# A change to a kernel

A Trainium2 kernel in Tile for eight cores. Each change is traced through the code before it is run; then its result is given, and at the end why.

## The reference

~~~python
import numpy as np
import jax
import jax.numpy as jnp
def _softmax(x, axis=-1):
    return jax.nn.softmax(x, axis=axis)
def _gelu(x):
    return jax.nn.gelu(x, approximate=True)
def _silu(x):
    return jax.nn.silu(x)
def _sigmoid(x):
    return jax.nn.sigmoid(x)
def _layernorm(x, axis=-1, eps=1e-5):
    m = jnp.mean(x, axis=axis, keepdims=True)
    v = jnp.var(x, axis=axis, keepdims=True)
    return (x - m) / jnp.sqrt(v + eps)
def _scatter_add(tgt, idx, src, axis=0):
    return tgt.at[idx].add(src)
def _segment_sum(src, seg, n):
    return jax.ops.segment_sum(src, seg, n)
kernel_name = 'mk_conv_seq_d2_conv_nchw256_8c8d96'
def setup_float32(seed: int = 0):
    np.random.seed(seed)
    _w = jnp.asarray
    def _rec_inputs():
        import jax
        import jax.numpy as jnp
        _gk = jax.random.key(0)
        x = -0.0002928 + 1 * jax.random.normal(jax.random.fold_in(_gk, 1), (4, 256, 64, 64), jnp.float32)
        return x
    x = _rec_inputs()
    def _L0_conv_setup():
        import jax, jax.numpy as jnp
        import numpy as np
        from jax import lax
        B, C, H, W = (4, 256, 64, 64)
        DN = ('NCHW', 'OIHW', 'NCHW')
        key = jax.random.key(0)
        k1, k2, k3, k4, k5 = jax.random.split(key, 5)
        x = jax.random.normal(k1, (B, C, H, W), dtype=jnp.float32)
        w1 = jax.random.normal(k2, (128, C, 7, 7), dtype=jnp.float32) * 0.02
        b1 = jax.random.normal(k3, (128,), dtype=jnp.float32) * 0.02
        w2 = jax.random.normal(k4, (49, 128, 1, 1), dtype=jnp.float32) * 0.02
        b2 = jax.random.normal(k5, (49,), dtype=jnp.float32) * 0.02
        return {'x': x, 'w1': w1, 'b1': b1, 'w2': w2, 'b2': b2}
    _L0_conv_all = _L0_conv_setup()
    _L0_conv_in = {k: v for k, v in _L0_conv_all.items() if k in ('w1', 'b1', 'w2', 'b2', )}
    del _L0_conv_all
    def _L1_conv_setup():
        import jax, jax.numpy as jnp
        import numpy as np
        EPS = 1e-05
        def _conv(x, w, stride=1, pad=0):
            return jax.lax.conv_general_dilated(x, w, window_strides=(stride, stride), padding=[(pad, pad), (pad, pad)], dimension_numbers=('NCHW', 'OIHW', 'NCHW'))
        def _bn_train(x, gamma, beta):
            mean = x.mean(axis=(0, 2, 3), keepdims=True)
            var = x.var(axis=(0, 2, 3), keepdims=True)
            xn = (x - mean) * jax.lax.rsqrt(var + EPS)
            return gamma[None, :, None, None] * xn + beta[None, :, None, None]
        key = jax.random.key(0)
        ks = jax.random.split(key, 4)
        N, Cin, H, W = (32, 256, 56, 56)
        mid = 64
        return {'x': jax.random.normal(ks[0], (N, Cin, H, W), jnp.float32), 'w1': jax.random.normal(ks[1], (mid, Cin, 1, 1), jnp.float32), 'g1': jnp.ones((mid,), jnp.float32), 'b1': jnp.zeros((mid,), jnp.float32), 'w2': jax.random.normal(ks[2], (mid, mid, 3, 3), jnp.float32), 'g2': jnp.ones((mid,), jnp.float32), 'b2': jnp.zeros((mid,), jnp.float32), 'w3': jax.random.normal(ks[3], (4 * mid, mid, 1, 1), jnp.float32), 'g3': jnp.ones((4 * mid,), jnp.float32), 'b3': jnp.zeros((4 * mid,), jnp.float32)}
    _L1_conv_all = _L1_conv_setup()
    _L1_conv_in = {k: v for k, v in _L1_conv_all.items() if k in ('w1', 'g1', 'b1', 'w2', 'g2', 'b2', 'w3', 'g3', 'b3', )}
    del _L1_conv_all
    return {
        "x": x,
        "L0_conv_w1": _L0_conv_in["w1"],
        "L0_conv_b1": _L0_conv_in["b1"],
        "L0_conv_w2": _L0_conv_in["w2"],
        "L0_conv_b2": _L0_conv_in["b2"],
        "L1_conv_w1": _L1_conv_in["w1"],
        "L1_conv_g1": _L1_conv_in["g1"],
        "L1_conv_b1": _L1_conv_in["b1"],
        "L1_conv_w2": _L1_conv_in["w2"],
        "L1_conv_g2": _L1_conv_in["g2"],
        "L1_conv_b2": _L1_conv_in["b2"],
        "L1_conv_w3": _L1_conv_in["w3"],
        "L1_conv_g3": _L1_conv_in["g3"],
        "L1_conv_b3": _L1_conv_in["b3"],
    }
def reference_float32(x, L0_conv_w1, L0_conv_b1, L0_conv_w2, L0_conv_b2, L1_conv_w1, L1_conv_g1, L1_conv_b1, L1_conv_w2, L1_conv_g2, L1_conv_b2, L1_conv_w3, L1_conv_g3, L1_conv_b3):
    import jax
    import jax.numpy as jnp
    def _L0_conv_ref(x, w1, b1, w2, b2):
        import jax, jax.numpy as jnp
        import numpy as np
        from jax import lax
        B, C, H, W = (4, 256, 64, 64)
        DN = ('NCHW', 'OIHW', 'NCHW')
        k = lax.conv_general_dilated(x, w1, window_strides=(1, 1), padding=[(6, 6), (6, 6)], rhs_dilation=(2, 2), dimension_numbers=DN) + b1[None, :, None, None]
        k = lax.conv_general_dilated(k, w2, window_strides=(1, 1), padding=[(0, 0), (0, 0)], dimension_numbers=DN) + b2[None, :, None, None]
        attn = jax.nn.softmax(k, axis=1)
        xp = jnp.pad(x, ((0, 0), (0, 0), (6, 6), (6, 6)))
        shifts = jnp.stack([xp[:, :, 2 * u:2 * u + x.shape[2], 2 * v:2 * v + x.shape[3]] for u in range(7) for v in range(7)], axis=1)
        return jnp.einsum('bkchw,bkhw->bchw', shifts, attn)
    def _L1_conv_ref(x, w1, g1, b1, w2, g2, b2, w3, g3, b3):
        import jax, jax.numpy as jnp
        import numpy as np
        EPS = 1e-05
        def _conv(x, w, stride=1, pad=0):
            return jax.lax.conv_general_dilated(x, w, window_strides=(stride, stride), padding=[(pad, pad), (pad, pad)], dimension_numbers=('NCHW', 'OIHW', 'NCHW'))
        def _bn_train(x, gamma, beta):
            mean = x.mean(axis=(0, 2, 3), keepdims=True)
            var = x.var(axis=(0, 2, 3), keepdims=True)
            xn = (x - mean) * jax.lax.rsqrt(var + EPS)
            return gamma[None, :, None, None] * xn + beta[None, :, None, None]
        residual = x
        h = jax.nn.relu(_bn_train(_conv(x, w1, 1, 0), g1, b1))
        h = jax.nn.relu(_bn_train(_conv(h, w2, 1, 1), g2, b2))
        h = _bn_train(_conv(h, w3, 1, 0), g3, b3)
        return jax.nn.relu(h + residual)
    def _gn(v, G=32, eps=1e-5):
        B_, C_, H_, W_ = v.shape
        g = v.reshape(B_, G, C_ // G, H_, W_)
        m = jnp.mean(g, axis=(2, 3, 4), keepdims=True)
        s = jnp.var(g, axis=(2, 3, 4), keepdims=True)
        return ((g - m) / jnp.sqrt(s + eps)).reshape(v.shape)
    def _ln_c(v, eps=1e-6):
        m = jnp.mean(v, axis=1, keepdims=True)
        s = jnp.var(v, axis=1, keepdims=True)
        return (v - m) / jnp.sqrt(s + eps)
    def _ln_t(v, eps=1e-5):
        m = jnp.mean(v, axis=-1, keepdims=True)
        s = jnp.var(v, axis=-1, keepdims=True)
        return (v - m) / jnp.sqrt(s + eps)
    def _to_tokens(v):
        B_, C_, H_, W_ = v.shape
        return v.reshape(B_, C_, H_ * W_).transpose(0, 2, 1)
    def _from_tokens(t, like):
        B_, C_, H_, W_ = like.shape
        return t.transpose(0, 2, 1).reshape(B_, C_, H_, W_)
    x = _L0_conv_ref(x, L0_conv_w1, L0_conv_b1, L0_conv_w2, L0_conv_b2)
    x = _L1_conv_ref(x, L1_conv_w1, L1_conv_g1, L1_conv_b1, L1_conv_w2, L1_conv_g2, L1_conv_b2, L1_conv_w3, L1_conv_g3, L1_conv_b3)
    return x
_drawn_inputs = setup_float32
def setup_float32(seed=0):
    import zlib
    import numpy as np
    out = dict(_drawn_inputs(seed))
    spreads = {'L1_conv_g1': (1.0, 0.2),
     'L1_conv_b1': (0.0, 0.1),
     'L1_conv_g2': (1.0, 0.2),
     'L1_conv_b2': (0.0, 0.1),
     'L1_conv_g3': (1.0, 0.2),
     'L1_conv_b3': (0.0, 0.1)}
    factors = {'L0_conv_b1': 8.0}
    for name, (base, spread) in spreads.items():
        noise = np.random.default_rng([zlib.crc32(name.encode()), seed]).standard_normal(out[name].shape)
        drawn = base * np.exp(spread * noise) if base else spread * noise
        out[name] = jnp.asarray(drawn.astype(out[name].dtype))
    for name, factor in factors.items():
        out[name] = (out[name] * factor).astype(out[name].dtype)
    return out
def setup_inputs():
    return {k: jnp.asarray(v).astype(jnp.bfloat16) for k, v in setup_float32(0).items()}
def reference(**inputs):
    out = reference_float32(**{k: v.astype(jnp.float32) for k, v in inputs.items()})
    return jax.tree.map(lambda v: v.astype(jnp.bfloat16), out)
~~~

## The kernel

This version passes the check below. Parts that the changes do not touch are left out, as marked.

~~~python
from contextlib import ExitStack
import ml_dtypes
import numpy as np
from concourse import bass, mybir
from concourse.kernels.custom_comms.operand import get_peer_info
from concourse.libnrt import ArmIdentity
BF = mybir.dt.bfloat16
F32 = mybir.dt.float32
ALU = mybir.AluOpType
ACT = mybir.ActivationFunctionType
ET = mybir.EngineType
AX = mybir.AxisListType
EPS = 1e-5
PAIRS = [((1, 1), (1, 2)), ((2, 1), (2, 2)), ((1, 3), (2, 3)), ((3, 1), (3, 2)), ((3, 3),)]
NT = {1: 4, 2: 4, 3: 3}
BOTH, TOP, BOT = 0, 1, 2
PHASE = {
    (0, 0): [(0, BOTH), (1, BOTH)],
    (0, 1): [(0, BOT), (1, BOT), (2, BOTH)],
    (1, 0): [(1, BOTH), (3, BOTH)],
    (1, 1): [(1, BOT), (2, BOT), (3, BOT), (4, BOTH)],
}
def input_shard_spec():
    return {"x": (("core_a", "core_b"), None, None, None)}
def _consts():
    bf = ml_dtypes.bfloat16
# ... lines 27 to 45 left out
    f2 = np.tile(np.eye(64, dtype=np.float32), (2, 2))
# ... lines 47 to 50 left out
    for r in range(8):
        for m in range(2):
            n = 1 / 8 if m == 0 else 1 / 16384
            sel3[4 * r + 2 * m, 3 * m], sel3[4 * r + 2 * m, 3 * m + 1] = n, -n
            sel3[4 * r + 2 * m + 1, 3 * m + 2] = n
# ... lines 56 to 58 left out
    hm[1, :64, 1] = 0
    return cb, cf, zsel[:49].reshape(49, -1).astype(bf), hm
def kernel(tc, ins, outs):
    nc = tc.nc
    out = outs[0]
    es = ExitStack()
    cb_np, cf_np, z_np, hm_np = _consts()
    cb_d = nc.inline_tensor(cb_np, name="cbf")
    cf_d = nc.inline_tensor(cf_np, name="cf32")
    z_d = nc.inline_tensor(z_np, name="zsel")
    hm_d = nc.inline_tensor(hm_np, name="hmask")
    by_logical = {ArmIdentity(k, n=128).logical: ArmIdentity(k, n=128) for k in range(128)}
    pid = nc.partition_id()
    half = pid % 2
    pp = es.enter_context(tc.sbuf_pool(name="persist", bufs=1))
    R = [pp.tile([128, 8, 512], BF, name=f"recv{k}") for k in range(8)]
    ev = [pp.tile([16 if i < 2 else 32, 128], F32, name=f"every{i}") for i in range(3)]
    EH = [pp.tile([128, 64], F32, name=f"eh{i}") for i in range(2)]
    cc = es.enter_context(
        tc.collective(
            replica_groups=[list(range(8))],
            shared_outs=[t[:] for t in (*R, *ev, *EH)],
            sems=12,
        )
    )
    sem_st, sem_halo, sem_r = cc.sems[0:3], cc.sems[3], cc.sems[4:12]
    cb = pp.tile([128, 128 + 32 + 147], BF, name="cb")
    cf = pp.tile([128, 256 + 9], F32, name="cf")
    zs = pp.tile([49, 8, 15, 32], BF, name="zs")
    hmask = pp.tile([128, 2], F32, name="hmask_t")
    ident = cb[:, 0:128]
    mask = cb[:, 128:160].rearrange("p (a b) -> p a b", a=2)
    fold = cb[:, 160:307].rearrange("p (a b) -> p a b", a=3)
    identf, foldf, selp, sel3 = cf[:, 0:128], cf[:, 128:256], cf[:, 256:259], cf[:, 259:265]
    xT = pp.tile([128, 4, 6, 256], BF, name="xT")
    w2T = pp.tile([128, 64], BF, name="w2T")
    w2Tp = pp.tile([128, 128], BF, name="w2Tp")
    bcol = pp.tile([128, 1], F32, name="bcol")
    w1cT = pp.tile([128, 2, 64], BF, name="w1cT")
    w3T = pp.tile([128, 256], BF, name="w3T")
    w3d = pp.tile([128, 2, 2, 64], BF, name="w3d")
    dgG = pp.tile([128, 2, 128], BF, name="dgG")
    w3s = pp.tile([128, 2, 2, 128], BF, name="w3s")
    w3z = pp.tile([128, 2, 256], BF, name="w3z")
    WB = pp.tile([128, 2, 3, 128], BF, name="WB")
    gb = pp.tile([128, 8], F32, name="gb")
    wp = es.enter_context(tc.sbuf_pool(name="wpool", bufs=2))
    dp = es.enter_context(tc.sbuf_pool(name="dpool", bufs=1))
    ps = es.enter_context(tc.psum_pool(name="ps", bufs=1))
    psB = es.enter_context(tc.psum_pool(name="psB", bufs=3))
    def bank(name, dt=F32):
        return psB.tile([128, 512 if dt == F32 else 1024], dt, name=name, tag="b")
    acc = {}
    wz = pp.tile([128, 512], BF, name="wz")
    epst = pp.tile([128, 1], F32, name="epst")
    def warm(n):
        b = bank("warm")
        for _ in range(n):
            nc.tensor.matmul(b[:], wz[:, 0:128], wz[:], start=True, stop=True)
    early_cm = tc.sbuf_pool(name="early", bufs=1)
    ep = early_cm.__enter__()
    xr = ep.tile([128, 2, 44, 64], BF, name="xr")
    ras = [[dp.tile([128, 11, 2, 76], BF, name=f"ra{a}_{m}") for a in range(3)] for m in range(2)]
    xc = ep.tile([128, 4, 24, 32], BF, name="xc")
    ms = tc.manual_schedule(engines={ET.PE, ET.DVE, ET.Activation, ET.SP})
    ms.__enter__()
    for h in range(2):
        nc.vector.memset(xr[:, :, 38 * h : 38 * h + 6, :], 0.0)
    for t in ras[0] + ras[1]:
        nc.gpsimd.memset(t[:, :, :, 0:6], 0.0)
        nc.gpsimd.memset(t[:, :, :, 70:76], 0.0)
    for r in (0, 23):
        nc.gpsimd.memset(xc[:, :, r, :], 0.0)
    x = ins["x"]
    def load_x(m):
        nc.sync.dma_start(
            out=xr[:, m, bass.ds(6 - 6 * half, 38), :],
            in_=x[0, m * 128 : m * 128 + 128, bass.ds(half * 26, 38), :],
        )
    w1d = ins["L0_conv_w1"]
    w1t = [ep.tile([128, 128, 49], BF, name="w1raw", bufs=2) for _ in range(2)]
    def load_w1(m, c0, c1):
        nc.sync.dma_start(
            out=w1t[m][:, c0:c1].rearrange("o c t -> o (c t)"),
            in_=w1d[:, m * 128 + c0 : m * 128 + c1].rearrange("o c u v -> o (c u v)"),
        )
    w2raw = ep.tile([49, 128], BF, name="w2raw")
    b1c = ep.tile([128, 1], BF, name="b1c")
    b2c = ep.tile([128, 1], BF, name="b2c")
    nc.vector.memset(wz[:], 0.0)
    nc.vector.memset(epst[:], EPS)
    nc.vector.memset(w2T[:], 0.0)
    nc.vector.memset(w2Tp[:], 0.0)
# ... lines 152 to 158 left out
    load_w1(1, 0, 128)
    nc.sync.dma_start(out=b1c[:], in_=ins["L0_conv_b1"].rearrange("(o a) -> o a", a=1))
    nc.sync.dma_start(out=b2c[64:113, :], in_=ins["L0_conv_b2"].rearrange("(o a) -> o a", a=1))
    nc.sync.dma_start(out=zs[:].rearrange("p a b c -> p (a b c)"), in_=z_d[:, :])
    nc.sync.dma_start(out=cf[:], in_=cf_d[:, :])
    nc.sync.dma_start(out=hmask[:], in_=hm_d[bass.ds(half, 1), :, :].rearrange("a p c -> p (a c)"))
    w1c = ep.tile([64, 256], BF, name="w1c")
    nc.sync.dma_start(out=w1c[:], in_=ins["L1_conv_w1"].rearrange("o c a b -> o (c a b)"))
    w2c = ep.tile([64, 64, 9], BF, name="w2c")
    nc.sync.dma_start(
        out=w2c[:].rearrange("o i t -> o (i t)"), in_=ins["L1_conv_w2"].rearrange("o i a b -> o (i a b)")
    )
    w3c = ep.tile([128, 2, 64], BF, name="w3c")
    nc.sync.dma_start(out=w3c[:], in_=ins["L1_conv_w3"].rearrange("(m o) c a b -> o m (c a b)", m=2))
    gbr = ep.tile([128, 8], BF, name="gbr")
    for i, nm in enumerate(("g1", "b1", "g2", "b2")):
        for h in range(2):
            nc.sync.dma_start(
                out=gbr[h * 64 : h * 64 + 64, i : i + 1],
                in_=ins["L1_conv_" + nm].rearrange("(o a) -> o a", a=1),
            )
    for i, nm in enumerate(("g3", "b3")):
        nc.sync.dma_start(
            out=gbr[:, 4 + 2 * i : 6 + 2 * i], in_=ins["L1_conv_" + nm].rearrange("(m o) -> o m", m=2)
        )
    nc.gpsimd.memset(WB[:], 0.0)
    nc.gpsimd.memset(w3z[:], 0.0)
    dummy = ep.tile([128, 1], F32, name="dummy")
    nc.scalar.copy(dummy[:], epst[:])
    warm(9)
    pw = bank("pw2", BF)
    nc.tensor.transpose(pw[:, 0:49], w2raw[:, :], ident[0:49, 0:49])
    warm(12)
    nc.vector.tensor_copy(w2T[:, 0:49], pw[:, 0:49])
    nc.vector.tensor_copy(w2Tp[:, 64:113], pw[:, 0:49])
    def make_bias():
        pb = bank("pbias")
        nc.tensor.matmul(pb[:, 0:1], w2Tp[:], b1c[:], start=True, stop=True)
        nc.vector.tensor_tensor(bcol[:], pb[:, 0:1], b2c[:], ALU.add)
    W = {}
    G = {}
    def fuse(m, groups=range(7)):
        if groups[0] == 0:
            W[m] = wp.tile([128, 49, 64], BF, name="W")
            nc.gpsimd.memset(W[m][:, :, 49:64], 0.0)
        w = W[m]
        for t0 in (8 * g for g in groups):
            n = min(8, 49 - t0)
            if m == 0 and t0 >= 24:
                b = ps.tile([128, 512], F32, name="pfuse0", tag=f"acc{t0 // 8 - 2}")
            elif m == 1 and t0 % 16:
                b = ps.tile([128, 512], F32, name="pfuse1", tag=f"acc{3 + t0 // 16 % 2}")
            else:
                b = bank("pfuse")
            for t in range(n):
                nc.tensor.matmul(
                    b[:, t * 64 : t * 64 + 49], w1t[m][:, :, t0 + t], w2T[:, 0:49], start=True, stop=True
                )
            dst = w[:, t0 : t0 + n, 0:49]
            src = b[:, 0 : n * 64].rearrange("p (t k) -> p t k", k=64)[:, :, 0:49]
            if (t0 // 8) % 2:
                nc.vector.tensor_copy(dst, src)
            else:
                nc.scalar.copy(dst, src)
    def fuse_sums(m, part):
        w = W[m] if part == 0 else G[m][0]
        wv = w[:].rearrange("p (u v) k -> p u v k", u=7)
        if part == 0:
            g12 = wp.tile([128, 4, 3, 64], BF, name="G12")
            G[m] = (w, g12)
            for mu in range(4):
                nc.vector.tensor_tensor(g12[:, mu], wv[:, 2 * mu, 0:6:2], wv[:, 2 * mu, 1:6:2], ALU.add)
            W[m] = lambda a, b, mu, mv: (
                wv[:, 2 * mu, 2 * mv] if b == 1 else (wv[:, 2 * mu, 6] if mv == 3 else g12[:, mu, mv])
            )
            return
        g12 = G[m][1]
        wu2 = wp.tile([128, 3, 7, 64], BF, name="WU2")
        g32 = wp.tile([128, 3, 3, 64], BF, name="G32")
        g22 = wp.tile([128, 3, 3, 64], BF, name="G22")
        for mu in range(3):
            nc.vector.tensor_tensor(wu2[:, mu], wv[:, 2 * mu], wv[:, 2 * mu + 1], ALU.add)
        for mu in range(3):
            nc.vector.tensor_tensor(g22[:, mu], wu2[:, mu, 0:6:2], wu2[:, mu, 1:6:2], ALU.add)
        for mu in range(3):
            nc.vector.tensor_tensor(
                g32[:, mu], wv[:, 2 * mu + 1, 0:6:2], wv[:, 2 * mu + 1, 1:6:2], ALU.add
            )
        def g(a, b, mu, mv):
            if a == 2:
                if mu == 3:
                    return g(1, b, 3, mv)
                if b == 2:
                    return g22[:, mu, mv] if mv < 3 else wu2[:, mu, 6]
                return wu2[:, mu, 2 * mv + (b == 3)]
            u = 2 * mu + (a == 3)
            if b == 2:
                if mv == 3:
                    return wv[:, u, 6]
                return (g12 if a == 1 else g32)[:, mu, mv]
            return wv[:, u, 2 * mv + (b == 3)]
        W[m] = g
    D = {}
    def rows(m, a):
        xm = xr[:, m].rearrange("p (i f) w -> p i f w", f=4)
        t = ras[m][a - 1]
        if a == 1:
            nc.vector.tensor_tensor(t[:, :, :, 6:70], xm[:, :, 0:2, :], xm[:, :, 2:4, :], ALU.subtract)
        elif a == 2:
            nc.scalar.copy(t[:, :, :, 6:70], xm[:, :, 2:4, :])
        else:
            nc.vector.tensor_tensor(
                t[:, 0:10, :, 6:70], xm[:, 1:11, 0:2, :], xm[:, 0:10, 2:4, :], ALU.subtract
            )
    def cols(m, a, b):
        d = dp.tile([128, 11, 4, 19], BF, name=f"D{a}{b}" + (f"_{m}" if 3 in (a, b) else ""))
        n = 11 if a < 3 else 10
        src = ras[m][a - 1][:, 0:n].rearrange("p i h w -> p (i h) w").rearrange("p g (j f) -> p g f j", f=4)
        dst = d[:, 0:n].rearrange("p i (h w) j -> p (i h) w j", h=2)
        def tap(off, cnt=19):
            return src[:, :, off % 4 : off % 4 + 2, off // 4 : off // 4 + cnt]
        if b == 1:
            nc.vector.tensor_tensor(dst, tap(0), tap(2), ALU.subtract)
        else:
            nc.vector.tensor_tensor(dst[:, :, :, 0:18], tap(4, 18), tap(2, 18), ALU.subtract)
        D[m, a, b] = d
    def moving(m, a, b, mu, mv):
        if b != 2:
            return D[m, a, b][:, mu : mu + 8, :, mv : mv + 16]
        v = ras[m][a - 1][:].rearrange("p i h (j f) -> p (i h) f j", f=4)
        return v[:, 2 * mu : 2 * mu + 16, 2:4, mv : mv + 16]
    def compact(m):
        xm = xr[:, m].rearrange("p (r h) (w f) -> p r h f w", h=2, f=2)
        xcv = xc[:].rearrange("p (h f) r w -> p h f r w", h=2)
        for h in range(2):
            nc.gpsimd.tensor_copy(
                xcv[:, h, :, 1:23, :].rearrange("p f r w -> p r f w"), xm[:, :, h, :, :]
            )
    def make_xT(m, cs=range(4)):
        for c in cs:
# ... lines 299 to 307 left out
            if c % 2:
                nc.vector.tensor_copy(dst, src)
            else:
                nc.scalar.copy(dst, src)
    def accv(k, h, b):
        v = acc[k][h * 64 : h * 64 + 64, :]
        if b == 2:
            return v.rearrange("p (g f j) -> p g f j", f=2, j=16)
        return v.rearrange("p (i c j) -> p i c j", c=4, j=16)
    def conv(m, k, lo=0, hi=None):
        if k not in acc:
            acc[k] = ps.tile([128, 512], F32, name=f"acc{k}", tag=f"acc{k}")
        pr = PAIRS[k]
        if len(pr) == 2:
# ... lines 322 to 325 left out
            for i in range(max(len(s0), len(s1))):
                seq += s0[i : i + 1] + s1[i : i + 1]
        else:
            s = [(pr[0], mu, mv) for mu in range(3) for mv in range(3)]
            seq = [(i % 2, p, mu, mv) for i, (p, mu, mv) in enumerate(s)]
        last = {h: max(i for i, q in enumerate(seq) if q[0] == h) for h in range(2)}
        seen = set()
        for i, (h, (a, b), mu, mv) in enumerate(seq):
            if not lo <= i < (len(seq) if hi is None else hi):
                seen.add(h)
                continue
            nc.tensor.matmul(
                accv(k, h, b),
                W[m](a, b, mu, mv),
                moving(m, a, b, mu, mv),
                start=(m == 0 and h not in seen),
                stop=(m == 1 and i == last[h]),
            )
            seen.add(h)
    rows(0, 1)
    rows(0, 2)
# ... lines 347 to 351 left out
    conv(0, 0)
    ms.__exit__(None, None, None)
    pe_only = es.enter_context(ExitStack())
    pe_only.enter_context(tc.manual_schedule(engines={ET.PE}))
    conv(0, 1)
    rows(1, 1)
# ... lines 358 to 373 left out
    rows(1, 3)
    nc.vector.tensor_copy(gb[:], gbr[:])
    pw1 = bank("pw1c", BF)
    for m in range(2):
        nc.tensor.transpose(pw1[:, m * 64 : m * 64 + 64], w1c[:, m * 128 : m * 128 + 128], ident[0:64, 0:64])
    nc.scalar.copy(w1cT[:].rearrange("p m o -> p (m o)"), pw1[:, 0:128])
    w2d = ep.tile([64, 9, 2, 64], BF, name="w2d")
    for h in range(2):
        nc.gpsimd.tensor_copy(w2d[:, :, h, :], w2c[:].rearrange("o i t -> o t i"))
    pw2 = bank("pw2c", BF)
    for t in range(9):
        nc.tensor.transpose(
            pw2[:, t * 64 : t * 64 + 64], w2d[:, t].rearrange("o h i -> o (h i)"), ident[0:64, 0:64]
        )
    tv = pw2[:, 0:576].rearrange("p (y x o) -> p y x o", y=3, x=3)
    nc.vector.tensor_copy(WB[0:64, 0, :, 0:64], tv[0:64, 1])
    nc.vector.tensor_copy(WB[0:64, 0, :, 64:128], tv[0:64, 0])
    nc.vector.tensor_copy(WB[0:64, 1, :, 64:128], tv[0:64, 2])
    nc.vector.tensor_copy(WB[64:128, 0, :, 0:64], tv[64:128, 0])
    nc.vector.tensor_copy(WB[64:128, 1, :, 0:64], tv[64:128, 2])
    nc.vector.tensor_copy(WB[64:128, 1, :, 64:128], tv[64:128, 1])
    for h in range(2):
        nc.gpsimd.tensor_copy(w3d[:, :, h, :], w3c[:])
    pw3 = bank("pw3c", BF)
    for m in range(2):
        nc.tensor.transpose(
            pw3[:, m * 128 : m * 128 + 128], w3d[:, m].rearrange("o h c -> o (h c)"), ident
        )
    nc.scalar.copy(w3T[:], pw3[:, 0:256])
    for h in range(2):
        nc.gpsimd.tensor_copy(w3z[64 * h : 64 * h + 64, h, :], w3T[64 * h : 64 * h + 64, :])
    nc.gpsimd.memset(w3s[:], 0.0)
    for m in range(2):
        nc.gpsimd.tensor_scalar(dgG[:, m], ident, gb[:, 4 + m : 5 + m], None, ALU.mult)
    early_cm.__exit__(None, None, None)
    lp = es.enter_context(tc.sbuf_pool(name="late", bufs=1, reuse_waits="tile"))
    A = [lp.tile([128, 3, 2, 4, 4, 32], BF, name=f"A{f}") for f in range(2)]
    Y = lp.tile([128, 2, 32, 64], BF, name="Y")
    S = lp.tile([128, 17, 66], BF, name="S")
    nc.gpsimd.memset(S[:, :, 0:1], 0.0)
    nc.gpsimd.memset(S[:, :, 65:66], 0.0)
    P = {}
    def evacP(k):
        p = lp.tile([128, 512], BF, name=f"P{k}")
        if k == 1:
            nc.scalar.activation(p[:], acc[k][:], ACT.Identity, bias=bcol[:])
        else:
            nc.scalar.copy(p[:], acc[k][:])
        P[k] = p
    AT = {}
    SM = {}
    def phaseL(fh, fw):
        L = bank("L")
        lst = PHASE[fh, fw]
        for t in range(4):
            for i, (k, f) in enumerate(lst):
                nc.tensor.matmul(
                    L[:, t * 49 : t * 49 + 49],
                    P[k][:, t * 128 : t * 128 + 128],
                    fold[:, f],
                    start=(t == 0 and i == 0),
                    stop=(i == len(lst) - 1),
                    skip_group_check=True,
                )
        Lv = L[:, 0:196].rearrange("p (t k) -> p t k", t=4)
        mx = lp.tile([128, 4], F32, name="mx", bufs=2)
        nc.vector.tensor_reduce(mx[:], Lv, axis=AX.X, op=ALU.max, negate=True)
        e = lp.tile([128, 4, 49], F32, name="e", bufs=2)
        sm = lp.tile([128, 4], F32, name="sm", bufs=2)
        for t in range(4):
            nc.scalar.activation(
                e[:, t], Lv[:, t], ACT.Exp, bias=mx[:, t : t + 1], accum_out=sm[:, t : t + 1]
            )
        SM[fh, fw] = (e, sm)
    def phaseN(fh, fw):
        e, sm = SM[fh, fw]
        nc.vector.reciprocal(sm[:], sm[:])
        at = lp.tile([128, 4, 49], BF, name="at", bufs=2)
        nc.vector.tensor_tensor(at[:], e[:], sm[:].unsqueeze(2).to_broadcast([128, 4, 49]), ALU.mult)
        AT[fh, fw] = at
    def phaseT(fh, fw):
        at = AT[fh, fw]
        pt = bank("pat", BF)
        for t in range(4):
            nc.tensor.transpose(pt[0:49, t * 128 : t * 128 + 128], at[:, t, :], ident)
        aT = lp.tile([49, 8, 4, 16], BF, name="aT", bufs=2)
        nc.scalar.copy(aT[:].rearrange("p a b c -> p (a b c)"), pt[0:49, 0:512])
        AT[fh, fw] = aT
    def phaseG(fh, fw, bs=(1, 0, 2)):
        aT = AT[fh, fw]
        for b in bs:
            rhs_ok = [rh for rh in range(2) if (2 * rh + fh, b) not in ((0, 2), (3, 0))]
            G = bank("G")
            Gv = G[:].rearrange("p (r t c j s) -> p r t c j s", r=2, t=4, c=4, j=4)
            av = aT[:].rearrange("p (t r) c (j s) -> p r t c s j", r=2, s=4)
            for rh in rhs_ok:
                r = 2 * rh + fh
                for s4 in range(4):
                    s = 2 * s4 + fw
                    ri = 4 * (b - 1) - r + 7
                    nc.tensor.matmul(
                        Gv[:, rh, :, :, :, s4],
                        zs[0:49, s, ri : ri + 4, :].rearrange("p a b -> p (a b)"),
                        av[:, rh, :, :, s4, :],
                        start=True,
                        stop=True,
                        skip_group_check=True,
                    )
            r0, r1 = rhs_ok[0], rhs_ok[-1] + 1
            n = (r1 - r0) * 16
            nc.vector.tensor_tensor(
                A[fh][:, b, r0:r1].rearrange("p r t c (w f) -> p f (r t c) w", f=2)[:, fw],
                G[:, r0 * 256 : r1 * 256].rearrange("p (g w) -> p g w", w=16),
                mask[:, fw].unsqueeze(1).to_broadcast([128, n, 16]),
                ALU.mult,
            )
    HX = ps.tile([128, 512], F32, name="HX", tag="acc0")
    HZ = ps.tile([128, 512], F32, name="HZ", tag="acc1")
    def conv1(dst, hp, row, i0, n, p0, first):
        for m in range(2):
            nc.tensor.matmul(
                dst[hp * 64 : hp * 64 + 64, p0 * 64 : (p0 + n) * 64],
                w1cT[:, m, :],
                Y[:, m].rearrange("p (i f) w -> p i f w", f=4)[:, i0 : i0 + n, row, :],
                start=(m == 0 and first),
                stop=(m == 1),
                skip_group_check=True,
            )
    def involute(fh, parts=((0, 0, 0), (1, 0, 1), (0, 1, 0), (1, 1, 1))):
        for m, tp, on_act in parts:
# ... lines 504 to 566 left out
    mt.enter_context(tc.manual_schedule(engines={ET.PE, ET.DVE, ET.Activation}))
# ... lines 568 to 598 left out
    pe_only.enter_context(tc.manual_schedule(engines={ET.PE}))
    def small(n, cols, name):
        return lp.tile([n, cols], F32, name=name)
    def stats_exchange(i, st, ncol, fold_m):
        pr = bank(f"prow{i}")
        nc.tensor.matmul(pr[0:ncol, 0:128], st[:, 0:ncol], fold_m, start=True, stop=True)
        row = small(ncol, 128, f"row{i}")
        nc.vector.tensor_copy(row[:], pr[0:ncol, 0:128])
        inc = cc.remote_dma_broadcast_einops(
            ev[i][:], row[:], remote_sem=sem_st[i], repeat="R s f -> S (R s) f"
        )
        return inc
    def bn_local(i, tiles):
        bs = lp.tile([128, len(tiles), 6], F32, name=f"bs{i}")
        for j, t in enumerate(tiles):
            nc.vector.bn_stats(bs[:, j], t)
        return bn_finish(i, bs)
    def bn_finish(i, bs):
        st = small(128, 2, f"st{i}")
        nc.vector.bn_aggr(st[:], bs[:].rearrange("p a b -> p (a b)"))
        nc.vector.scalar_tensor_tensor(st[:, 1:2], st[:, 0:1], st[:, 0:1], st[:, 1:2], ALU.mult, ALU.add)
        return st
    def bn_affine(i):
        pg = bank(f"pg{i}")
        nc.tensor.matmul(pg[:, 0:3], ev[i][:], selp[0:16, :], start=True, stop=True)
        v = small(128, 1, f"v{i}")
        sc = small(128, 1, f"sc{i}")
        bi = small(128, 1, f"bi{i}")
        nc.vector.tensor_scalar(v[:], pg[:, 1:2], pg[:, 0:1], pg[:, 2:3], ALU.mult, ALU.add)
        nc.scalar.activation(v[:], v[:], ACT.Abs_reciprocal_sqrt, bias=epst[:])
        nc.vector.tensor_tensor(sc[:], v[:], gb[:, 2 * i : 2 * i + 1], ALU.mult)
        nc.vector.tensor_scalar(bi[:], pg[:, 1:2], sc[:], gb[:, 2 * i + 1 : 2 * i + 2], ALU.mult, ALU.add)
        return sc, bi
# ... lines 632 to 635 left out
        info = get_peer_info(arm.pa, peer.pa)
# ... lines 637 to 652 left out
    warm(5)
    cc.wait_inc(sem_st[0], inc0, acquire=[ev[0][:]])
    cc.wait_inc(sem_halo, 32, acquire=[e[:] for e in EH])
    sc, bi = bn_affine(0)
    warm(4)
    xv = HX[:].rearrange("p (i w) -> p i w", i=8)
    zv = HZ[:].rearrange("p (i w) -> p i w", i=8)
    def aff(dst, src, on):
        nc.vector.tensor_scalar(dst, src, sc[on], bi[on], ALU.mult, ALU.add)
        nc.vector.tensor_scalar(dst, dst, 0.0, None, ALU.max)
# ... lines 663 to 674 left out
    for n, (j0, nj) in enumerate(((0, 8), (8, 4), (12, 4))):
        c2 = ps.tile([128, 512], F32, name=f"C2_{n}", tag=f"acc{2 + n}")
        for i in range(6):
            bl, dx = i // 3, i % 3
            nc.tensor.matmul(
                c2[:, 0 : nj * 64],
                WB[:, bl, dx, :],
# ... lines 682 to 685 left out
        C2.append(c2[:, 0 : nj * 64])
    warm(4)
    bs1 = lp.tile([128, 4, 6], F32, name="bs1")
    for j, t in enumerate((C2[0][:, 0:256], C2[0][:, 256:512], C2[1], C2[2])):
        nc.vector.bn_stats(bs1[:, j], t)
    st = small(128, 2, "st1")
    nc.vector.bn_aggr(st[:], bs1[:].rearrange("p a b -> p (a b)"))
    nc.vector.scalar_tensor_tensor(st[:, 1:2], st[:, 0:1], st[:, 0:1], st[:, 1:2], ALU.mult, ALU.add)
    inc1 = stats_exchange(1, st, 2, foldf)
    warm(5)
    cc.wait_inc(sem_st[1], inc1, acquire=[ev[1][:]])
    sc, bi = bn_affine(1)
    warm(6)
    H2 = []
    hs = small(128, 4, "hs")
    for q in range(4):
        h2 = lp.tile([128, 256], BF, name=f"H2_{q}")
        src = C2[0][:, 256 * q : 256 * q + 256] if q < 2 else C2[q - 1]
        if q >= 2:
            tmp = lp.tile([128, 256], F32, name="h2tmp", bufs=2)
            nc.vector.tensor_scalar(tmp[:], src, sc[:], bi[:], ALU.mult, ALU.add)
            nc.vector.tensor_scalar(h2[:], tmp[:], 0.0, 0.0, ALU.max, ALU.add, accum_out=hs[:, q : q + 1])
        else:
            nc.scalar.activation(h2[:], src, ACT.Relu, bias=bi[:], scale=sc[:], accum_out=hs[:, q : q + 1])
        H2.append(h2)
    cnt = [0]
    slots = [("acc0", ps), ("acc1", ps), ("b", psB), ("b", psB), ("b", psB), ("acc2", ps), ("acc3", ps), ("acc4", ps)]
    def conv3(m, q, tag=None):
        tg, pool = slots[cnt[0] % 8]
        cnt[0] += 1
        t = pool.tile([128, 512], F32, name="c3", tag=tg)
        for par in range(2):
            nc.tensor.matmul(
                t[:].rearrange("p (j r w) -> p r j w", r=2, w=64)[:, par],
                w3z[:, par, m * 128 : m * 128 + 128],
                H2[q][:],
                start=(par == 0),
                stop=True,
                skip_group_check=True,
            )
        return t
    bs3 = lp.tile([128, 4, 6], F32, name="bs3")
    sq3 = small(128, 4, "sq3")
    st3 = small(128, 4, "st3")
    hst = small(128, 1, "hst")
    hsb = lp.tile([128, 2], BF, name="hsb")
    nc.vector.tensor_reduce(hst[:], hs[:], axis=AX.X, op=ALU.add)
    nc.vector.tensor_copy(hsb[:, 0:1], hst[:])
    nc.vector.tensor_tensor(hsb[:, 1:2], hst[:], hsb[:, 0:1], ALU.subtract)
    for n, q in enumerate((0, 2, 1, 3)):
# ... lines 736 to 738 left out
        junk = lp.tile([128, 512], BF, name="junk", bufs=2)
        nc.scalar.activation(junk[:], t[:], ACT.Square, accum_out=sq3[:, q : q + 1])
    pm = bank("pm")
    for i in range(2):
        nc.tensor.matmul(pm[:, 0:1], w3T[:, 128:256], hsb[:, i : i + 1], start=(i == 0), stop=(i == 1))
    warm(2)
    nc.vector.tensor_copy(st3[:, 2:3], pm[:, 0:1])
    nc.vector.bn_aggr(st3[:, 0:2], bs3[:].rearrange("p a b -> p (a b)"))
    nc.vector.scalar_tensor_tensor(
        st3[:, 1:2], st3[:, 0:1], st3[:, 0:1], st3[:, 1:2], ALU.mult, ALU.add
    )
    nc.vector.tensor_reduce(st3[:, 3:4], sq3[:], axis=AX.X, op=ALU.add)
    FT = {}
    def preload(k):
        m, q = k // 4, k % 4
        FT[k] = (
            ps.tile([128, 512], F32, name=f"FT{k}", tag=f"acc{k}")
            if k < 5
            else psB.tile([128, 512], F32, name=f"FT{k}", tag="b")
        )
        nc.tensor.matmul(
            FT[k][:],
            ident,
            Y[:, m, 8 * q : 8 * q + 8, :].rearrange("p h w -> p (h w)"),
            start=True,
            stop=False,
            skip_group_check=True,
        )
    preload(0)
    preload(1)
    inc2 = stats_exchange(2, st3, 4, identf)
    for k in range(2, 5):
        preload(k)
    warm(5)
    cc.wait_inc(sem_st[2], inc2, acquire=[ev[2][:]])
    pg = bank("pg3")
    nc.tensor.matmul(pg[:, 0:6], ev[2][:], sel3[0:32, :], start=True, stop=True)
    sc3 = small(128, 2, "sc3")
    bi3 = small(128, 2, "bi3")
    v3 = small(128, 2, "v3")
    dg = lp.tile([128, 2, 128], BF, name="dg")
    pw3s = bank("pw3s")
    for m in range(2):
        c = slice(m, m + 1)
        g = [pg[:, 3 * m + i : 3 * m + i + 1] for i in range(3)]
        nc.vector.tensor_scalar(v3[:, c], g[1], g[0], g[2], ALU.mult, ALU.add)
        nc.scalar.activation(v3[:, c], v3[:, c], ACT.Abs_reciprocal_sqrt, bias=epst[:])
        nc.vector.tensor_scalar(dg[:, m], dgG[:, m], v3[:, c], None, ALU.mult)
        nc.tensor.matmul(
            pw3s[:, m * 128 : m * 128 + 128],
            w3d[:, m].rearrange("o h c -> o (h c)"),
            dg[:, m],
            start=True,
            stop=True,
            skip_group_check=True,
        )
    for m in range(2):
        c = slice(m, m + 1)
        for h in range(2):
            nc.vector.tensor_copy(
                w3s[64 * h : 64 * h + 64, m, h], pw3s[64 * h : 64 * h + 64, m * 128 : m * 128 + 128]
            )
        nc.vector.tensor_tensor(sc3[:, c], v3[:, c], gb[:, 4 + m : 5 + m], ALU.mult)
        nc.vector.tensor_scalar(
            bi3[:, c], pg[:, 3 * m + 1 : 3 * m + 2], sc3[:, c], gb[:, 6 + m : 7 + m], ALU.mult, ALU.add
        )
    F = [lp.tile([128, 512], BF, name=f"F{k}") for k in range(8)]
    for k in range(8):
        m, q = k // 4, k % 4
        if k > 4:
            preload(k)
        for par in range(2):
            nc.tensor.matmul(
                FT[k][:].rearrange("p (j r w) -> p r j w", r=2, w=64)[:, par],
                w3s[:, m, par],
                H2[q][:],
                start=False,
                stop=True,
                skip_group_check=True,
            )
        if k % 2:
            nc.vector.tensor_scalar(F[k][:], FT[k][:], bi3[:, m : m + 1], 0.0, ALU.add, ALU.max)
        else:
            nc.scalar.activation(F[k][:], FT[k][:], ACT.Relu, bias=bi3[:, m : m + 1])
    def dst(r, k):
        m, q = k // 4, k % 4
        h = 32 * (r % 2) + 8 * q
        return out[r // 2, 128 * m : 128 * m + 128, h : h + 8, :].rearrange("c h w -> c (h w)")
    for arm in tc.SwitchCoreId([ET.Pool, ET.SP, ET.Activation], n=128):
        r = arm.logical % 8
        if r == 0:
            for k in range(5):
                nc.sync.dma_start(out=dst(0, k), in_=F[k][:])
            for k in range(5, 8):
                nc.scalar.dma_start(out=dst(0, k), in_=F[k][:])
            n = sum(
                bin(get_peer_info(by_logical[arm.logical + i].pa, arm.pa).peer_dma_mask).count("1")
                for i in range(1, 8)
            )
            for k in range(8):
                cc.wait_inc(sem_r[k], n, acquire=[R[k][:]])
                for i in range(1, 8):
                    eng = nc.sync if k == 0 or (7 * k + i) % 2 else nc.scalar
                    eng.dma_start(out=dst(i, k), in_=R[k][:, i, :])
        else:
            peer = by_logical[arm.logical - r]
            info = get_peer_info(arm.pa, peer.pa)
            for k in range(8):
                cc.remote_dma(
                    R[k][:, r, :],
                    F[k][:],
                    remote_sem=sem_r[k],
                    pid=info.peer_pid,
                    routing_id=info.peer_routing_id,
                    dma_engine_mask=info.peer_dma_mask,
                )
    es.close()
~~~

## The check

Each version is built for the chip and then run in the instruction-level simulator with its race detector on. The run must end, and the outputs must be finite and agree with the reference within bounds. A version can fail by a data race, a semaphore race, a deadlock, NaN or inf, wrong values, a read of memory that it has not written, or a refusal by the build. The simulator fills memory that was never written with NaN and refuses most reads of bytes that still belong to an earlier tile. Tile gives a tile its slot at its first write; tiles of one tag take their slots in the order in which the code first writes them, while other ready work may be reordered; a deadlock over slots is found when the kernel is built.

## Change 1, to the kernel above

~~~diff
--- before.py
+++ after.py
@@ -71,17 +71,17 @@
     pid = nc.partition_id()
     half = pid % 2
     pp = es.enter_context(tc.sbuf_pool(name="persist", bufs=1))
-    R = [pp.tile([128, 8, 512], BF, name=f"recv{k}") for k in range(8)]
+    R = [pp.tile([128, 8, 512 * n], BF, name=f"recv{k}") for k, n in enumerate((1, 1, 2, 4))]
     ev = [pp.tile([16 if i < 2 else 32, 128], F32, name=f"every{i}") for i in range(3)]
     EH = [pp.tile([128, 64], F32, name=f"eh{i}") for i in range(2)]
     cc = es.enter_context(
         tc.collective(
             replica_groups=[list(range(8))],
             shared_outs=[t[:] for t in (*R, *ev, *EH)],
-            sems=12,
+            sems=8,
         )
     )
-    sem_st, sem_halo, sem_r = cc.sems[0:3], cc.sems[3], cc.sems[4:12]
+    sem_st, sem_halo, sem_r = cc.sems[0:3], cc.sems[3], cc.sems[4:8]
     cb = pp.tile([128, 128 + 32 + 147], BF, name="cb")
     cf = pp.tile([128, 256 + 9], F32, name="cf")
     zs = pp.tile([49, 8, 15, 32], BF, name="zs")
@@ -96,9 +96,8 @@
     bcol = pp.tile([128, 1], F32, name="bcol")
     w1cT = pp.tile([128, 2, 64], BF, name="w1cT")
     w3T = pp.tile([128, 256], BF, name="w3T")
-    w3d = pp.tile([128, 2, 2, 64], BF, name="w3d")
     dgG = pp.tile([128, 2, 128], BF, name="dgG")
-    w3s = pp.tile([128, 2, 2, 128], BF, name="w3s")
+    w3dz = pp.tile([128, 2, 2, 128], BF, name="w3dz")
     w3z = pp.tile([128, 2, 256], BF, name="w3z")
     WB = pp.tile([128, 2, 3, 128], BF, name="WB")
     gb = pp.tile([128, 8], F32, name="gb")
@@ -182,6 +181,7 @@
             out=gbr[:, 4 + 2 * i : 6 + 2 * i], in_=ins["L1_conv_" + nm].rearrange("(m o) -> o m", m=2)
         )
     nc.gpsimd.memset(WB[:], 0.0)
+    nc.gpsimd.memset(w3dz[:], 0.0)
     nc.gpsimd.memset(w3z[:], 0.0)
     dummy = ep.tile([128, 1], F32, name="dummy")
     nc.scalar.copy(dummy[:], epst[:])
@@ -393,6 +393,9 @@
     nc.vector.tensor_copy(WB[64:128, 1, :, 0:64], tv[64:128, 2])
     nc.vector.tensor_copy(WB[64:128, 1, :, 64:128], tv[64:128, 1])
     for h in range(2):
+        nc.gpsimd.tensor_copy(w3dz[:, :, h, 64 * h : 64 * h + 64], w3c[:])
+    w3d = ep.tile([128, 2, 2, 64], BF, name="w3d")
+    for h in range(2):
         nc.gpsimd.tensor_copy(w3d[:, :, h, :], w3c[:])
     pw3 = bank("pw3c", BF)
     for m in range(2):
@@ -402,7 +405,6 @@
     nc.scalar.copy(w3T[:], pw3[:, 0:256])
     for h in range(2):
         nc.gpsimd.tensor_copy(w3z[64 * h : 64 * h + 64, h, :], w3T[64 * h : 64 * h + 64, :])
-    nc.gpsimd.memset(w3s[:], 0.0)
     for m in range(2):
         nc.gpsimd.tensor_scalar(dgG[:, m], ident, gb[:, 4 + m : 5 + m], None, ALU.mult)
     early_cm.__exit__(None, None, None)
@@ -764,7 +766,21 @@
             stop=False,
             skip_group_check=True,
         )
-    preload(0)
+    pe_only.close()
+    fs = es.enter_context(ExitStack())
+    fs.enter_context(tc.manual_schedule(engines={ET.PE, ET.DVE, ET.Activation}))
+    def c3mm(k, lhs, start):
+        for par in range(2):
+            nc.tensor.matmul(
+                FT[k][:].rearrange("p (j r w) -> p r j w", r=2, w=64)[:, par],
+                lhs[:, par],
+                H2[k % 4][:],
+                start=(start and par == 0),
+                stop=True,
+                skip_group_check=True,
+            )
+    FT[0] = ps.tile([128, 512], F32, name="FT0", tag="acc0")
+    c3mm(0, w3z[:, :, 0:128], True)
     preload(1)
     inc2 = stats_exchange(2, st3, 4, identf)
     for k in range(2, 5):
@@ -773,83 +789,105 @@
     cc.wait_inc(sem_st[2], inc2, acquire=[ev[2][:]])
     pg = bank("pg3")
     nc.tensor.matmul(pg[:, 0:6], ev[2][:], sel3[0:32, :], start=True, stop=True)
+    warm(4)
     sc3 = small(128, 2, "sc3")
     bi3 = small(128, 2, "bi3")
     v3 = small(128, 2, "v3")
     dg = lp.tile([128, 2, 128], BF, name="dg")
+    w3s = [lp.tile([128, 2, 128], BF, name=f"w3s{m}") for m in range(2)]
+    F = [lp.tile([128, 512], BF, name=f"F{k}") for k in range(8)]
     pw3s = bank("pw3s")
-    for m in range(2):
+    def w3scale(m):
+        nc.scalar.activation(dg[:, m], dgG[:, m], ACT.Identity, scale=v3[:, m : m + 1])
+        for par in range(2):
+            nc.tensor.matmul(
+                pw3s[:, par * 128 : par * 128 + 128],
+                w3dz[:, m, par],
+                dg[:, m],
+                start=True,
+                stop=True,
+                skip_group_check=True,
+            )
+        nc.scalar.copy(w3s[m][:].rearrange("p a b -> p (a b)"), pw3s[:, 0:256])
+    def make_sc(m):
         c = slice(m, m + 1)
-        g = [pg[:, 3 * m + i : 3 * m + i + 1] for i in range(3)]
-        nc.vector.tensor_scalar(v3[:, c], g[1], g[0], g[2], ALU.mult, ALU.add)
-        nc.scalar.activation(v3[:, c], v3[:, c], ACT.Abs_reciprocal_sqrt, bias=epst[:])
-        nc.vector.tensor_scalar(dg[:, m], dgG[:, m], v3[:, c], None, ALU.mult)
-        nc.tensor.matmul(
-            pw3s[:, m * 128 : m * 128 + 128],
-            w3d[:, m].rearrange("o h c -> o (h c)"),
-            dg[:, m],
-            start=True,
-            stop=True,
-            skip_group_check=True,
-        )
-    for m in range(2):
+        nc.vector.tensor_tensor(sc3[:, c], v3[:, c], gb[:, 4 + m : 5 + m], ALU.mult)
+    def make_bi(m):
         c = slice(m, m + 1)
-        for h in range(2):
-            nc.vector.tensor_copy(
-                w3s[64 * h : 64 * h + 64, m, h], pw3s[64 * h : 64 * h + 64, m * 128 : m * 128 + 128]
-            )
-        nc.vector.tensor_tensor(sc3[:, c], v3[:, c], gb[:, 4 + m : 5 + m], ALU.mult)
         nc.vector.tensor_scalar(
             bi3[:, c], pg[:, 3 * m + 1 : 3 * m + 2], sc3[:, c], gb[:, 6 + m : 7 + m], ALU.mult, ALU.add
         )
-    F = [lp.tile([128, 512], BF, name=f"F{k}") for k in range(8)]
-    for k in range(8):
-        m, q = k // 4, k % 4
-        if k > 4:
-            preload(k)
-        for par in range(2):
-            nc.tensor.matmul(
-                FT[k][:].rearrange("p (j r w) -> p r j w", r=2, w=64)[:, par],
-                w3s[:, m, par],
-                H2[q][:],
-                start=False,
-                stop=True,
-                skip_group_check=True,
-            )
-        if k % 2:
+    def relu(k, on_act):
+        m = k // 4
+        if on_act:
+            nc.scalar.activation(F[k][:], FT[k][:], ACT.Relu, bias=bi3[:, m : m + 1])
+        else:
             nc.vector.tensor_scalar(F[k][:], FT[k][:], bi3[:, m : m + 1], 0.0, ALU.add, ALU.max)
-        else:
-            nc.scalar.activation(F[k][:], FT[k][:], ACT.Relu, bias=bi3[:, m : m + 1])
-    def dst(r, k):
+    for m in range(2):
+        g = [pg[:, 3 * m + i : 3 * m + i + 1] for i in range(3)]
+        nc.vector.tensor_scalar(v3[:, m : m + 1], g[1], g[0], g[2], ALU.mult, ALU.add)
+    nc.scalar.activation(v3[:, 0:1], v3[:, 0:1], ACT.Abs_reciprocal_sqrt, bias=epst[:])
+    make_sc(0)
+    ftmp = lp.tile([128, 512], F32, name="ftmp")
+    nc.vector.scalar_tensor_tensor(
+        ftmp[:], FT[0][:], sc3[:, 0:1], Y[:, 0, 0:8, :].rearrange("p h w -> p (h w)"), ALU.mult, ALU.add
+    )
+    w3scale(0)
+    nc.scalar.activation(v3[:, 1:2], v3[:, 1:2], ACT.Abs_reciprocal_sqrt, bias=epst[:])
+    make_bi(0)
+    make_sc(1)
+    make_bi(1)
+    preload(5)
+    nc.scalar.activation(F[0][:], ftmp[:], ACT.Relu, bias=bi3[:, 0:1])
+    c3mm(1, w3s[0], False)
+    c3mm(2, w3s[0], False)
+    c3mm(3, w3s[0], False)
+    relu(1, False)
+    w3scale(1)
+    relu(2, True)
+    preload(6)
+    c3mm(4, w3s[1], False)
+    relu(3, False)
+    c3mm(5, w3s[1], False)
+    relu(4, True)
+    preload(7)
+    c3mm(6, w3s[1], False)
+    relu(5, False)
+    c3mm(7, w3s[1], False)
+    relu(6, True)
+    relu(7, False)
+    fs.close()
+    GRP = [(0, 1), (1, 1), (2, 2), (4, 4)]
+    def dst(r, k, n):
         m, q = k // 4, k % 4
         h = 32 * (r % 2) + 8 * q
-        return out[r // 2, 128 * m : 128 * m + 128, h : h + 8, :].rearrange("c h w -> c (h w)")
+        return out[r // 2, 128 * m : 128 * m + 128, h : h + 8 * n, :].rearrange("c h w -> c (h w)")
     for arm in tc.SwitchCoreId([ET.Pool, ET.SP, ET.Activation], n=128):
         r = arm.logical % 8
         if r == 0:
-            for k in range(5):
-                nc.sync.dma_start(out=dst(0, k), in_=F[k][:])
-            for k in range(5, 8):
-                nc.scalar.dma_start(out=dst(0, k), in_=F[k][:])
+            for k in range(8):
+                eng = nc.sync if k < 5 else nc.scalar
+                eng.dma_start(out=dst(0, k, 1), in_=F[k][:])
             n = sum(
                 bin(get_peer_info(by_logical[arm.logical + i].pa, arm.pa).peer_dma_mask).count("1")
                 for i in range(1, 8)
             )
-            for k in range(8):
-                cc.wait_inc(sem_r[k], n, acquire=[R[k][:]])
+            for g, (k, nk) in enumerate(GRP):
+                cc.wait_inc(sem_r[g], n * nk, acquire=[R[g][:]])
                 for i in range(1, 8):
-                    eng = nc.sync if k == 0 or (7 * k + i) % 2 else nc.scalar
-                    eng.dma_start(out=dst(i, k), in_=R[k][:, i, :])
+                    eng = nc.scalar if k == 1 and i % 2 == 0 else nc.sync
+                    eng.dma_start(out=dst(i, k, nk), in_=R[g][:, i, :])
         else:
             peer = by_logical[arm.logical - r]
             info = get_peer_info(arm.pa, peer.pa)
-            for k in range(8):
-                cc.remote_dma(
-                    R[k][:, r, :],
-                    F[k][:],
-                    remote_sem=sem_r[k],
-                    pid=info.peer_pid,
-                    routing_id=info.peer_routing_id,
-                    dma_engine_mask=info.peer_dma_mask,
-                )
+            for g, (k0, nk) in enumerate(GRP):
+                for k in range(k0, k0 + nk):
+                    cc.remote_dma(
+                        R[g][:, r, 512 * (k - k0) : 512 * (k - k0) + 512],
+                        F[k][:],
+                        remote_sem=sem_r[g],
+                        pid=info.peer_pid,
+                        routing_id=info.peer_routing_id,
+                        dma_engine_mask=info.peer_dma_mask,
+                    )
     es.close()
~~~

### Trace

1. Hunks in order.
 - `R` shrinks from eight tiles to four, of width 512·(1,1,2,4). `sems` goes 12→8, and `sem_r` becomes four semaphores.
 - `w3d` leaves `persist` for `early`. `w3s` leaves `persist`, and `w3dz` [128,2,2,128] joins it with a Pool memset and two Pool copies from `w3c`.
 - The `w3s` memset is removed.
 - `preload(0)` goes. `FT[0]` (acc0) is filled by `c3mm(0, w3z...)`, and `pe_only` closes in favour of `fs` (PE, DVE, ACT).
 - The tail is rewritten: an extra `warm(4)`, one `pw3s` bank used twice, two `w3s` tiles, `ftmp`, `w3scale`/`make_sc`/`make_bi`/`relu`, and preloads 5 to 7 interleaved.
 - `GRP` groups the output; the wait becomes `n * nk`.

2. Receive buffers. Old row: 8 tiles × 8 × 512. New: 8 × 512 × (1+1+2+4), also 65536 bytes per partition. The first group (0,1) sends `F[0]` to `R[0][:, r, 0:512]`. Group (2,2) sends k=2 to columns 0:512 and k=3 to 512:1024. Group (4,4) with k=7 uses 512·3=1536 to 2048, the tile's end. No slice overlaps another, since r separates the senders.

3. Output shapes. `dst(i,2,2)` has m=0, q=2, h=32(i%2)+16, 16 rows × 64 = 1024, equal to `R[2][:, i, :]`. `dst(i,4,4)` has m=1, q=0, 32 rows × 64 = 2048, equal to `R[3]`. Groups 0 and 1 give 8 rows × 64 = 512. Rows and channel halves are covered exactly once.

4. Can a grouped wait pass early? `n` sums the mask bits over seven peers for one transfer each, and nk transfers per peer give n·nk. The Trainium skill's page on DMA warns that two DMAs sharing a semaphore can satisfy an intermediate count. Here `cc.wait_inc(sem_r[g], n * nk, ...)` asks for the total of everything that ever increments it, so no partial set reaches it. `cc.sems[4:8]` has four entries against four groups, and no index falls on `sem_halo` at 3.

5. Who writes `w3dz`? The memset covers all of it. Then `w3dz[:, :, h, 64 * h : 64 * h + 64]` takes `w3c[:]`; both are [128,2,64]. It is SBUF to SBUF on Pool, which is legal, and Tile orders the overlapping memset first. `w3c` is still in `early` at that point.

6. Does moved `w3d` outlive its pool? Its writes are the two Pool copies and its one reader is the `pw3` transpose, both before `early_cm.__exit__`. The old late reader, the `pw3s` matmul, now reads `w3dz[:, m, par]`. No later `w3d` name remains.

7. `w3s` without the memset. With `w3dz[:, m, par]` stationary, the product has the scaled weights on partitions 64·par to 64·par+63 and zeros elsewhere, because the other 64 stationary columns are zero. `nc.scalar.copy(w3s[m]..., pw3s[:, 0:256])` therefore writes all 2×128 columns, zeros included, matching the former memset plus quarter copies. Both parities use `start=True` in one bank; the second clears bits, not the first one's data, and nothing accumulates afterwards.

8. `FT[0]`. Parity 0 has start=True and clears the bank's bits; parity 1 writes the other row columns with bits clear and so overwrites. All 512 columns become unscaled conv3 for m=0, q=0. `w3z[:, :, 0:128]` indexed `[:, par]` is [128,128]. Then `ftmp = FT0*sc3[0] + Y[:,0,0:8]` and ReLU adds `bi3[0]`; sc3 is v3·gamma, so the value matches the old diagonal scaling. The `scalar_tensor_tensor` has one PSUM input, the rest SBUF, and all operands start at partition 0.

9. `FT[1]` to `FT[7]`. `preload` sets all 512 bits with the identity matmul of Y; `c3mm(k, ..., False)` adds. Weights are `w3s[0]` for k=1..3 and `w3s[1]` for k=4..7, and H2 is indexed k%4. Every k from 0 to 7 gets one ReLU.

10. Tag `b`, three banks. First writes run: prow2, warm, pg3, warm, pw3s, FT5, FT6, FT7. Taking the slots in rotation with pg3 in s0, warm is s1 and pw3s s2. FT5 takes s0 after `make_bi(1)` has read pg; that read is coded before `preload(5)`. FT6 takes s1, held by an unread warm tile. FT7 takes s2 after the second `pw3s` copy inside `w3scale(1)`, before `preload(7)`. If FT5 takes warm's bank instead, FT6 can take pg3's. No tile needs a release coded after it.

11. Could the manual queues close a cycle? ACT: rsqrt0, dg0, w3s0 copy, rsqrt1, F0, dg1, w3s1 copy, relu 2, 4, 6. DVE: v3 twice, sc0, ftmp, bi0, sc1, bi1, relu 1, 3, 5, 7. PE: w3scale0, preload5, c3mm 1-3, w3scale1, preload6, c3mm 4, 5, preload7, c3mm 6, 7. preload5 may need DVE's bi1, which needs rsqrt1, which follows a copy of matmuls already ahead of preload5. w3scale1's matmuls need dg1, behind F0, which needs ftmp and bi0 only. All edges point backwards in code.

12. Bank conflict on `pw3s`? ACT copies while PE wants to write the second use. Tile tracks that write-after-read on the same tile, and serialises the bank between the two engines. `pg` readers are all DVE. ACT on `v3[:, 1:2]` and DVE on `v3[:, 0:1]` touch different columns.

13. Operands: `activation(..., ACT.Identity, scale=v3[:, m : m + 1])` uses a [128,1] scale, which the ScalarE page of the Trainium skill allows; source and output are bf16 SBUF. `pe_only.close()` precedes `fs`, and `fs.close()` precedes the core switch.

14. Space. `persist` falls by 512 bytes (−512 −1024 +1024), `early` gains 512, `late` gains 2·512 + 2048 = 3072. Tiles in `involute` and its neighbours are partly left out, so the total cannot be formed. The printed tiles come to roughly 158,400 for persist, wpool and dpool and near 53,000 for late, against about 212,992: about 1.5 KB spare before hidden tiles. This remains the open risk.

15. Weighing: the values, counts, slots and orders close on printed lines. The riskiest new access is the grouped read of `R[g]`, closed by the wait for n·nk. The unresolved point is the late pool's growth, which hidden lines decide. The forecast is a pass.

Verdict before the run: it passes the check (chance of passing: 80 in 100).

### Result

The version passed the check.

## Why change 1 passed

A near version gave wrong values:

~~~text
AssertionError: relative error 9.420705e-01 > 2e-2
assert 0.9420705293132451 < 0.02
~~~

From that version to this one:

~~~diff
--- before.py
+++ after.py
@@ -182,4 +182,5 @@
         )
     nc.gpsimd.memset(WB[:], 0.0)
+    nc.gpsimd.memset(w3dz[:], 0.0)
     nc.gpsimd.memset(w3z[:], 0.0)
     dummy = ep.tile([128, 1], F32, name="dummy")
@@ -405,5 +406,4 @@
     for h in range(2):
         nc.gpsimd.tensor_copy(w3z[64 * h : 64 * h + 64, h, :], w3T[64 * h : 64 * h + 64, :])
-    nc.gpsimd.memset(w3dz[:], 0.0)
     for m in range(2):
         nc.gpsimd.tensor_scalar(dgG[:, m], ident, gb[:, 4 + m : 5 + m], None, ALU.mult)
~~~

The riskiest point is the zeroing of `w3dz`, the stationary operand from which `w3scale` builds `w3s[m]`. Half of each 128-column block must be zero, and the other half must hold `w3c`. The kernel writes `nc.gpsimd.memset(w3dz[:], 0.0)` beside the `WB` and `w3z` memsets, ahead of `nc.gpsimd.tensor_copy(w3dz[:, :, h, 64 * h : 64 * h + 64], w3c[:])`. The rule comes from the language: Tile tracks write-after-write in the order the code gives, so the copies land on top of the zeros.

The near version put the same memset after those copies and after the `w3z` copies, before the `dgG` products. Every write was then ordered and every byte written, so no race or NaN arises, but the weights are erased. `w3dz[:, m, par]` is zero, hence `pw3s` and both `w3s` tiles are zero. `c3mm(k, ..., False)` adds nothing for k = 1 to 7, leaving the residual from `preload(k)` plus `bi3`. Only `F[0]` survives, because `FT[0]` uses `w3z`. Losing the scaled branch in seven of eight blocks fits the finite error 0.942 against 0.02. The message names no tile, but the two versions differ only in this memset.

With the memset first, the zero halves are also what lets one `nc.scalar.copy` fill all of `w3s[m]` and replace the old `w3s` memset.

The trace in hindsight. Step 5 decided it: it found that the memset covers all of `w3dz` and comes before the two copies. Step 7 then followed the zero columns into `pw3s` and `w3s[m]`.

Recounted: 65536 bytes for `R` before and after; 512, 1024 and 1024 bytes in the `persist` change; 3072 added in `late`; reads of `w3s[0]` for k = 1 to 3 and `w3s[1]` for k = 4 to 7.

Step 14 left space open, because tiles in left-out lines could not be counted; the pass settles that the pools fit. The pass also bears out what steps 10 and 11 conclude, that neither the slots nor the queues deadlock; it does not show which slot each tile took. The chip itself was not run.

To carry over. When a change gives a partly zero weight tile its own memset and copies, check that the memset stands before the copies in the code: Tile keeps that order, so a late memset erases the weights with no race reported.
